# A change to a kernel

A Trainium2 kernel in raw Bass. Each change is traced through the code before it is run; then its result is given, and at the end why.

## The inputs

From the reference program:

~~~python
kernel_name = 'mk_decoder_postln_d2_seqx_r4_0848f8'
~~~

The reference program's inputs, by name, type and shape:

~~~text
x: float32 [4, 512, 256]
ctx_1024: float32 [4, 512, 256]
mask_BxSxS2_ik0: int32 [4, 512, 512]
L0_attn_W_qkv: float32 [256, 3072]
L0_attn_W_out: float32 [1024, 256]
L0_attn_b_out: float32 [256]
L0_xattn_Wq: float32 [256, 256]
L0_xattn_bq: float32 [256]
L0_xattn_Wk: float32 [256, 256]
L0_xattn_bk: float32 [256]
L0_xattn_Wv: float32 [256, 256]
L0_xattn_bv: float32 [256]
L0_xattn_rel_pos_emb: float32 [255, 16]
L0_ffn_gate_w: float32 [8, 256]
L0_ffn_w1: float32 [8, 1024, 256]
L0_ffn_w2: float32 [8, 256, 1024]
L0_ffn_w3: float32 [8, 1024, 256]
L1_attn_norm_w: float32 [4, 256]
L1_attn_W_in: float32 [4, 1024, 256]
L1_attn_conv_w: float32 [4, 512, 4]
L1_attn_conv_b: float32 [4, 512]
L1_attn_W_x: float32 [4, 96, 512]
L1_attn_W_dt: float32 [4, 512, 64]
L1_attn_b_dt: float32 [4, 512]
L1_attn_A_log: float32 [4, 512, 16]
L1_attn_D: float32 [4, 512]
L1_attn_W_out: float32 [4, 256, 512]
L1_xattn_qkv_w: float32 [768, 256]
L1_xattn_qkv_b: float32 [768]
L1_xattn_sa_out_w: float32 [256, 256]
L1_xattn_sa_out_b: float32 [256]
L1_xattn_in_proj_w: float32 [768, 256]
L1_xattn_in_proj_b: float32 [768]
L1_xattn_mha_out_w: float32 [256, 256]
L1_xattn_mha_out_b: float32 [256]
L1_xattn_lin1_w: float32 [1024, 256]
L1_xattn_lin1_b: float32 [1024]
L1_xattn_lin2_w: float32 [256, 1024]
L1_xattn_lin2_b: float32 [256]
L1_xattn_ln1_g: float32 [256]
L1_xattn_ln1_b: float32 [256]
L1_xattn_ln2_g: float32 [256]
L1_xattn_ln2_b: float32 [256]
L1_xattn_ln3_g: float32 [256]
L1_xattn_ln3_b: float32 [256]
L1_ffn_w_gate: float32 [1024, 256]
L1_ffn_w_up: float32 [1024, 256]
L1_ffn_w_down: float32 [256, 1024]
~~~

## The kernel

This version passes the check below. Parts that the changes do not touch are left out, as marked.

~~~python
import math
from contextlib import ExitStack
import concourse.bass as bass
from concourse import mybir
F32 = mybir.dt.float32
BF16 = mybir.dt.bfloat16
I32 = mybir.dt.int32
ALU = mybir.AluOpType
ACT = mybir.ActivationFunctionType
AX = mybir.AxisListType
P = 128
EXPERT = 6144
# ... lines 13 to 19 left out
LN_D, LN_N = 2, 9
AT_A, AT_B, AT_E, AT_N = 0, 32, 64, 80
OT_A, OT_B, OT_E, OT_N = 0, 8, 12, 14
LAG = 3
# ... lines 24 to 29 stand in the diff
class Count:
    def __init__(self, n, p, starts=None, order=None):
        self.n, self.p = n, p
        starts = starts or (p,)
        size = {g: e - g for g, e in zip(starts, starts[1:] + (n,))}
        at, self.at = 4 * p, {}
        for r, q, g in order or [(r, q, p) for r in range(2) for q in range(2)]:
            for u in range(g, g + size[g]):
                self.at[r, q, u] = at + u - g
            at += size[g]
        assert at == 4 * n
    def one(self, b, u):
        return b * self.p + u
    def __call__(self, b, u):
        return self.one(b, u) if u < self.p else self.at[b.r, b.p, u]
# ... lines 45 to 58 left out
class LnCount:
    turn = ((3, 0), (3, 1), (4, 0), (4, 1), (5, 0), (5, 1), (6, 0), (7, 0), (6, 1), (7, 1), (8, 0), (8, 1))
    def __call__(self, b, i):
        return b * 2 + i if i < 2 else b + 8 if i == 2 else 12 + b.r * 12 + self.turn.index((i, b.p))
def place(count, b, u, m):
    return count(b, u) % m if isinstance(b, Two) else u % m
LN = LnCount()
N_LAYER, N_BATCH, N_ITEM, N_STATE, N_STEP = 4, 4, 16, 16, 32
TURNS = ("cv0", "cv1", "cv2", "cv3", "o0", "o1", "o2", "xp", "o3", "dt0", "dt1", "dt2", "dt3",
         "z0", "z1", "z2", "z3", "t0", "t1", "xi0", "xi1", "xi2", "xi3")
O_SLOT = (10, 11, 12, 15)
CONV_SLOT = (11, 13, 17, 18)
CV_SLOT, CV_OUT = (0, 2, 3, 4, 6, 7, 8, 9), (3, 5, 8, 10)
D_SLOT = {4: 1, 5: 2, 7: 3}
Z_SLOT = (21, 23, 24, 25)
# ... lines 74 to 86 stand in the diff
LN64 = math.log(64.0)
def decoder(nc, d, out):
    B, S, D = d["x"].shape
    T = S // P
    KC = D // P
    NL = 4
    DI = 512
    NS = 16
    F = 1024
    FC = F // P
    NE = 8
    CI = DI // P
    with ExitStack() as ctx:
        def sb(name, shape, dt=F32):
            return ctx.enter_context(nc.sbuf_tensor(name, shape, dt))
        def sem(name):
            return ctx.enter_context(nc.semaphore(name))
        PS = ctx.enter_context(nc.psum_tensor("PS", [P, 8, 512], F32))
        ident = sb("ident", [P, P])
# ... lines 106 to 110 left out
        mcol = sb("mcol", [P, NL, M_N])
# ... lines 112 to 119 left out
        bst = sb("bst", [P, T, 6])
        mv = sb("mv", [P, T, 2])
        std = sb("std", [P, T])
        rstd = sb("rstd", [P, T])
# ... lines 124 to 149 left out
        slots = sb("slots", [P, 2 * T], I32)
# ... lines 151 to 167 left out
        bst_e = [sb(f"bst_e{p}", [P, T, 6]) for p in range(2)]
        mv_e = [sb(f"mv_e{p}", [P, T, 2]) for p in range(2)]
        std_e = [sb(f"std_e{p}", [P, T]) for p in range(2)]
        rstd_e = [sb(f"rstd_e{p}", [P, T]) for p in range(2)]
        AR = sb("AR", [P, ARENA])
# ... lines 173 to 201 left out
        rep = ar([P, 12, D])
# ... lines 203 to 234 left out
        mWin, mWx, mWdt, dgc = wv(0, KC, 2 * DI), wv(2048, CI, P), AR[0:64, 2560:3072], wv(3072, 16, P)
        ar = Arena(5120)
        m_xi = ar([P, CI, 515])
        m_t = ar([P, CI, 512])
        m_hn = ar([P, T, D])
# ... lines 240 to 248 left out
        R_all = ar([P, B, T, D])
# ... lines 250 to 255 left out
        assert ar.at == 34316
# ... lines 257 to 262 left out
        y_of = lambda i: m_t if i < N_ITEM - 1 else m_dl
        ar = Arena(7168)
        rep_e = ar([P, 12, D])
        e_pT0 = ar([P, 2, 4, 512])
        assert ar.at <= 15884
# ... lines 268 to 277 left out
        at_probs = ar.at
# ... lines 279 to 281 left out
        at_xt = ar.at
# ... lines 283 to 307 left out
        ld_x1, ld_cb, gathered = sem("ld_x1"), [sem(f"ld_cb{p}") for p in range(2)], [sem(f"gathered{k}") for k in range(4)]
        st_x2, ld_x2, ld_rep = sem("st_x2"), [sem(f"ld_x2{p}") for p in range(2)], sem("ld_rep")
# ... lines 310 to 312 left out
        top_ok, rank_ps, slot_ok, lists, places = (sem("top_ok"), sem("rank_ps"), sem("slot_ok"),
                                            sem("lists"), sem("places"))
        q_rnd, wred_ok = sem("q_rnd"), sem("wred_ok")
# ... lines 316 to 322 stand in the diff
        act_set = sem("act_set")
        dve_set = sem("dve_set")
        wmean_ps, wmean_ok = sem("wmean_ps"), sem("wmean_ok")
# ... lines 326 to 329 left out
        dve_own_x = sem("dve_own_x")
# ... lines 331 to 334 left out
        ln_mv, ln_std, ln_out = sem("ln_mv"), sem("ln_std"), sem("ln_out")
# ... lines 336 to 342 left out
        sh_ps, sh_ev = sem("sh_ps"), sem("sh_ev")
# ... lines 344 to 346 left out
        d_t, d_min, d_w, d_lb, d_lin, d_delta, d_du = (sem("d_t"), sem("d_min"), sem("d_w"), sem("d_lb"), sem("d_lin"),
                                                       sem("d_delta"), sem("d_du"))
        d_bb, d_dA, d_bx, d_scan, d_hc, d_y, d_dd, d_yz = (sem("d_bb"), sem("d_dA"), sem("d_bx"), sem("d_scan"),
                                                             sem("d_hc"), sem("d_y"), sem("d_dd"), sem("d_yz"))
# ... lines 351 to 367 left out
        def kmaj(a):
            return a.rearrange("(c p) n -> p c n", p=P)
# ... lines 370 to 372 left out
        winp = wv(W_INP, KC, 3 * D)
        wval, wsa, wmha = wv(W_VAL, KC, D), wv(W_SA, KC, D), wv(W_MHA, KC, D)
        wlin1, wlin2 = wv(W_LIN1, KC, F), wv(W_LIN2, FC, D)
# ... lines 376 to 389 left out
            def link(self, ins):
                self.mark(ins)
                self.wait()
# ... lines 393 to 395 left out
        def _(sp):
            sp.dma_start(rep, d["rep"].rearrange("(o r) n -> o r n", o=1).to_broadcast([P, 12, D])).then_inc(ld_const, 16)
            sp.dma_start(cols[:], d["cols"]).then_inc(ld_const, 16)
            sp.dma_start(mcol[:], d["mcol"].rearrange("l p n -> p l n")).then_inc(ld_const, 16)
            sp.dma_start(gateW[:], kmaj(d["gate_w"])).then_inc(ld_const, 16)
# ... lines 401 to 404 left out
            sp.dma_start(wqkv, kmaj(d["wqkv"])).then_inc(ld_a, 16)
            sp.dma_start(waout, kmaj(d["waout"])).then_inc(ld_b, 16)
            sp.dma_start(wbq, kmaj(d["wbq"])).then_inc(ld_b, 16)
            sp.dma_start(wbk, kmaj(d["wbk"])).then_inc(ld_b, 16)
            sp.dma_start(wbv, kmaj(d["wbv"])).then_inc(ld_b, 16)
# ... lines 410 to 413 left out
            def attention_loads(b, more):
# ... lines 415 to 420 left out
                sp.wait_ge(ln_out, LN(b, 1) * T + T)
# ... lines 422 to 425 left out
            sp.dma_start(w_raw[:, 0:4096].rearrange("p (c n) -> p c n", c=KC), kmaj(d["wgu"])).then_inc(ld_raw, 16)
            sp.dma_start(w_raw[:, 4096:6144].rearrange("p (c n) -> p c n", c=FC), kmaj(d["wdn"])).then_inc(ld_raw, 16)
# ... lines 428 to 438 left out
            with sp.Fori(1, NT_MOE // 3) as j:
                for k in range(3):
                    sp.wait_ge(x_o, j * 3 + k - 2)
                    r = expert_loads(j * 3 + k, k)
# ... lines 443 to 455 stand in the diff
            for k in range(3):
                sp.wait_ge(st_y[k], NT_MOE // 3 * 16)
            for b in range(B):
                sp.dma_start(c_b[b][:, 0], d["x1"][b].rearrange("(t p) n -> p t n", p=P)).then_inc(ld_x1, 16)
            for b in range(B):
                sp.wait_ge(ln_out, LN(b, 2) * T + T)
                sp.dma_start(d["x2"][b].rearrange("(t p) n -> p t n", p=P), R_all[:, b]).then_inc(st_x2, 16)
# ... lines 463 to 466 left out
            def c_spread(j, w):
# ... lines 468 to 470 left out
                for s in range(2):
                    n = 2 * (w % NP) + s
                    sp.dma_start(m_cb[64 * s:64 * s + 64, w % 4, :],
                                 d["cs"][j % 2][n:n + 1, :].to_broadcast([64, 512])).then_inc(ld_c[w % 4], 16)
# ... lines 475 to 478 left out
            def fill_delta(j, c):
                G = CI * j + c
                sp.wait_ge(d_delta, 2 * j + c // 2 + 1)
# ... lines 482 to 484 left out
            def fill_delta_x(j, c):
                G = CI * j + c
                sp.wait_ge(d_du, 2 * j + c // 2 + 1)
# ... lines 488 to 500 stand in the diff
                sp.dma_start(ctx_b(b), d["ctx"][b.b].rearrange("(t p) n -> p t n", p=P)).then_inc(ld_cb[b.p], 16)
            c_out(0)
            fill_delta(0, 0)
            fill_delta(0, 1)
            fill_delta_x(0, 0)
            for i in range(N_ITEM):
                l, b = i // B, i % B
                for w in range(N_STEP):
# ... lines 509 to 512 left out
                        fill_delta_x(i, FILL_DU[w])
                    if i + 1 < N_ITEM and w == 28:
                        fill_delta(i + 1, 0)
                    if i + 1 < N_ITEM and w == 31:
# ... lines 517 to 535 stand in the diff
                        sp.wait_ge(sh_ps, turn(i, "dt3") + 1)
                        weights(l + 1, "x")
                    if n == 13 and b == 0 and l > 0:
                        sp.wait_ge(sh_ps, turn(i, "o3") + 1)
                        weights(l, "out")
            sp.wait_ge(sh_ev, turn(N_ITEM, "o3") + 1)
            ctx_load(Two(0, 1))
            x2_load(Two(0, 1))
            def store(b):
                sp.wait_ge(ln_out, LN(b, LN_N - 1) * T + T)
                sp.dma_start(out[b.b].rearrange("(t p) n -> p t n", p=P), e_X[b.p]).then_inc(st_out[b.p], 16)
            for p in range(2):
                sp.wait_ge(ln_mv, LN(Two(0, p), 5) + 1)
                ctx_load(Two(1, p))
            for p in range(2):
                sp.wait_ge(ln_mv, LN(Two(0, p), 7) + 1)
                x2_load(Two(1, p))
            for r in range(B // 2):
                for p in range(2):
                    store(Two(r, p))
# ... lines 556 to 558 left out
        def _(pool):
            pool.memset(ident[:], 0.0).then_inc(const_set, 1)
# ... lines 561 to 588 left out
            pool.affine_select(out=ident[:], in_=ident[:], compare_op=ALU.not_equal, fill=1.0, base=0,
# ... lines 590 to 596 left out
            def scale(b, at, n, probs):
# ... lines 598 to 615 left out
            def conv_weights(l, c):
                for k in range(4):
                    at = M_CW + 4 * c + k
# ... lines 619 to 644 left out
            def split(j, k):
                if k == 0:
                    pool.wait_ge(d_r0, 2 * j + 1)
                    pool.tensor_tensor(m_r1, m_r0, m_h1, ALU.subtract).then_inc(d_r1, 1)
                else:
                    pool.wait_ge(d_r0, 2 * j + 2)
                    pool.tensor_tensor(m_r2, m_r1, m_h2, ALU.subtract).then_inc(d_r1, 1)
# ... lines 652 to 658 left out
            def delta(j, hf):
                h2 = slice(2 * hf, 2 * hf + 2)
                pool.wait_ge(d_lin, 2 * j + hf + 1)
                pool.tensor_tensor(m_dl[:, h2, :], m_dl[:, h2, :], m_u[hf], ALU.add).then_inc(d_delta, 1)
            def delta_x(j, hf):
                h2 = slice(2 * hf, 2 * hf + 2)
                pool.wait_ge(d_delta, 2 * j + hf + 1)
                pool.tensor_tensor(m_du[:, h2, :], m_dl[:, h2, :], m_xc[:, h2, :], ALU.mult).then_inc(d_du, 1)
            def start_of(i, w):
                j = i + 1
                if i >= 0 and j % B == B - 1 and j // B + 1 < NL and w in CONV_SLOT:
                    if w == CONV_SLOT[0]:
                        pool.wait_ge(sh_ps, turn(i, "cv3") + 1)
# ... lines 672 to 692 left out
            def weighted(W):
# ... lines 694 to 698 left out
                pool.tensor_tensor(m_HC[:, W % 3], m_H[:, W % 3, :].rearrange("p (c s) -> p c s", c=2),
                                   m_cb[:, W % 4:W % 4 + 1, :].to_broadcast([P, 2, 512]), ALU.mult).then_inc(d_hc, 1)
            def gated(i, hf):
# ... lines 702 to 706 left out
                pool.tensor_tensor(z, z, y_of(i)[:, h2, :], ALU.mult).then_inc(d_yz, 1)
            for w in range(N_STEP):
                start_of(-1, w)
            for i in range(N_ITEM):
                for w in range(N_STEP):
# ... lines 712 to 715 left out
                    if i + 1 < N_ITEM:
                        start_of(i, w)
            for hf in range(2):
                gated(N_ITEM - 1, hf)
            for r in range(B // 2):
                for p in range(2):
                    scale(Two(r, p), AT_E, 16, e_probs)
        @block.scalar
        def _(act):
# ... lines 725 to 733 left out
                act.wait_ge(tr_ps, TR(base, u) + 1)
                act.activation(dst, PS[:, 6, :].rearrange("p (t q) -> p t q", q=P)
                               if len(dst.shape) == 3 else PS[:, 6, :], ACT.Copy).then_inc(tr_a, 1)
# ... lines 737 to 743 stand in the diff
                s0, g0 = AT(b, at), GT(b, at // 4)
                def exps(i):
                    s = s0 + i
# ... lines 747 to 750 left out
                    for q in range(2):
                        ins = act.activation(probs[:, i % 4, q, :], src(i, q), ACT.Exp, scale=-1.0 if at == AT_B else 1.0,
# ... lines 753 to 761 left out
                for i in range(n + LAG):
                    if at == AT_B and i % 2 == 0:
# ... lines 764 to 766 left out
                    if i >= LAG and at != AT_B:
# ... lines 768 to 788 left out
            def attention(b, following):
                attend(b, AT_A, 32, lambda i, q: PS[:, 2 * (i % 2) + q, :], 2, probs, pT)
                for c in range(4):
                    pj(b, PJ_BK + c, b_kT[:, c, :], ACT.Identity, bias=cols[:, C_BK + c:C_BK + c + 1])
                    if c == 0:
                        ln(b, 0)
# ... lines 795 to 800 left out
                ln(b, 1)
# ... lines 802 to 836 left out
            def norm_sum(j):
                b = j % B
                if j < B:
                    act.wait_ge(ln_out, LN(b, 2) * T + T)
                else:
                    act.wait_ge(sh_ev, turn(j - 3, "o3") + 1)
                if j > 0:
                    act.wait_ge(sh_ps, turn(j - 3, "t1") + 1)
                for t in range(T):
                    ins = act.activation(m_hn[:, t, :], R_all[:, b, t, :], ACT.Square, accum_out=ss[:, t:t + 1])
# ... lines 847 to 849 left out
            def norm(j):
                b = j % B
                act.wait_ge(d_rms, j + 1)
                for t in range(T):
# ... lines 854 to 891 stand in the diff
                    if j > 0:
                        act.wait_ge(st_c, 16 * j)
                    src = taken(i, "xp")
# ... lines 895 to 897 left out
                    act.sem_inc(sh_ev, 1)
# ... lines 899 to 901 left out
                if w == 17 and j > 0:
                    act.wait_ge(d_delta, 2 * j)
                    act.wait_ge(d_yz, 2 * i)
                if 17 <= w < 21:
# ... lines 906 to 911 left out
                    act.activation(m_dl[:, c, :], src, ACT.Relu, bias=bias).then_inc(sh_ev, 1)
# ... lines 913 to 915 left out
                for hf in range(2):
# ... lines 917 to 922 left out
                    if w == 18 + 3 * hf:
                        act.wait_ge(sh_ev, turn(i, f"dt{2 * hf + 1}") + 1)
# ... lines 925 to 938 left out
            def silus(i):
                if i + 1 < N_ITEM:
                    act.wait_ge(sh_ev, turn(i, "cv3") + 1)
                    act.activation(m_xc, m_xc, ACT.Silu).then_inc(d_xc, 1)
                if i >= 0:
                    act.wait_ge(sh_ev, turn(i - 1, "z3") + 1)
                    act.activation(m_sz[i % 2], m_sz[i % 2], ACT.Silu).then_inc(d_sz, 1)
                act.preload_act_table_set("natural_log_exp_and_others")
            def taken_y(i, hf):
                if i < N_ITEM - 1 and hf == 0:
                    act.wait_ge(d_lin, 2 * (i + 2))
                if i == N_ITEM - 1:
                    act.wait_ge(d_yz, 2 * i)
                act.wait_ge(d_y, N_STEP * i + 2 * NP * (hf + 1))
                act.activation(y_of(i)[:, 2 * hf:2 * hf + 2, :], PS[:, 2 * hf:2 * hf + 2, :], ACT.Copy).then_inc(d_yc, 1)
            def decay(W):
# ... lines 955 to 960 left out
                for half in range(2):
                    at = M_A + (2 * c + half) * NP + q
                    ins = act.activation(m_dA[:, W % 4, half, 1:512], m_dlr[:, G % 2, half, 1:512], ACT.Exp,
                                         scale=mcol[:, i // B, at:at + 1])
                ins.then_inc(d_dA, 1)
            act.preload_act_table_set("natural_log_exp_and_others")
            ln(0, 2)
# ... lines 968 to 970 left out
            for w in range(N_STEP):
                start_of(-1, w)
                moved(-1, w)
                if w == 2:
# ... lines 975 to 982 stand in the diff
                decay(W)
            for i in range(N_ITEM):
                for w in range(N_STEP):
# ... lines 986 to 988 left out
                    if i + 1 < N_ITEM:
                        start_of(i, w)
                    if i + 2 < N_ITEM:
                        moved(i, w)
                    if W + 3 < N_STEP * N_ITEM:
# ... lines 994 to 996 left out
                    if i + 2 < N_ITEM:
                        opening(i, w)
            for hf in range(2):
                taken_y(N_ITEM - 1, hf)
            def ln_e(b, i):
                act.wait_ge(ln_mv, LN(b, i) + 1)
                act.activation(std_e[b.p][:], mv_e[b.p][:, :, 1], ACT.Sqrt, bias=epsc[:, 0:1]).then_inc(ln_std, 1)
# ... lines 1004 to 1026 left out
            for r in range(B // 2):
                pair = (Two(r, 0), Two(r, 1))
                ahead = (Two(r + 1, 0), Two(r + 1, 1)) if r + 1 < B // 2 else ()
# ... lines 1030 to 1073 left out
        def _(pe):
            pe.wait_ge(const_set, 22)
            pe.wait_ge(dve_set, 1)
            def tr(b, u, src, c0=0, ln=None):
# ... lines 1078 to 1080 left out
                for t in range(T):
                    if ln is not None:
                        pe.wait_ge(ln_out, LN(b, ln) * T + t + 1)
# ... lines 1084 to 1100 left out
            def attend(b, at, n, qT, kT, V, per, ot, masked, probs, pT, between=None):
# ... lines 1102 to 1133 left out
                def summed(i):
                    x = i - LAG - 4
                    if x >= 0:
                        u, c = x // 4, x % 4
                        bank = u if per == 2 else u // 2
                        if c == 0:
                            pe.wait_ge(pt_a, s0 + 4 * u + 4)
                            pe.wait_ge(pt_v, s0 + 4 * u + 4)
                            if bank >= 2:
                                pe.wait_ge(o_sb, o0 + bank - 1)
# ... lines 1144 to 1197 left out
            def attention(b, following):
# ... lines 1199 to 1221 left out
                for t in range(T):
                    for m in range(4):
                        ins = pe.transpose(PS[:, t, m * P:(m + 1) * P], b_oT[:, m, t * P:(t + 1) * P], ident[:])
# ... lines 1225 to 1230 left out
                tr(b, TR_LNB, X, ln=1)
# ... lines 1232 to 1252 left out
            def token_T(j, jj, k):
                pe.wait_ge(ld_tok[k], jj * 16 + 16)
                for c in range(KC):
                    ins = pe.transpose(PS[:, 4, c * P:(c + 1) * P], x_tok[:, k, c * P:(c + 1) * P], ident[:])
# ... lines 1257 to 1259 left out
            def expert(jj, k, last):
# ... lines 1261 to 1264 left out
                for hf in range(2):
                    for f in range(4):
                        for w, bank in ((xw1[k], 2 * hf), (xw3[k], 2 * hf + 1)):
                            for kc in range(KC):
                                f0 = (4 * hf + f) * P
                                ins = pe.matmul(PS[:, bank, f * P:(f + 1) * P], w[:, kc, f0:f0 + P], x_T[:, kc, :],
# ... lines 1271 to 1282 left out
                for k in range(3):
                    expert(j, k, False)
            for k in range(3):
# ... lines 1286 to 1328 stand in the diff
                        ins = pe.matmul(bank, mWx[:, c, :], m_xc[:, c, :], start=c == 0, stop=c == CI - 1)
                    if w == 14:
                        ins.then_inc(sh_ps, 1)
# ... lines 1332 to 1342 stand in the diff
                    t = O_SLOT.index(w)
                    bank = free(i, f"o{t}")
                    if t == 0:
                        pe.wait_ge(d_yz, 2 * i)
                        pe.wait_ge(ld_wo, ((i - 1) // B + 1) * 16)
                    for c in range(CI):
                        ins = pe.matmul(bank[:, 0:D], m_sz[(i - 1) % 2][:, c, t * P:(t + 1) * P], mWout[:, c, :],
                                        start=c == 0, stop=c == CI - 1)
                    ins.then_inc(sh_ps, 1)
            def spread(W):
# ... lines 1353 to 1357 left out
                for s in range(2):
                    ins = pe.matmul(PS[64 * s:64 * s + 64, 6, :], sel[64:128, 2 * q + s:2 * q + s + 1].to_broadcast([64, 64]),
# ... lines 1360 to 1366 left out
            def add_up(W):
                i, w = W // N_STEP, W % N_STEP
                c, q = w // NP, w % NP
                pe.wait_ge(d_hc, W + 1)
                for half in range(2):
# ... lines 1372 to 1377 stand in the diff
                start_of(-1, w)
                opening(-1, w)
            spread(0)
            for i in range(N_ITEM):
                for w in range(N_STEP):
                    W = N_STEP * i + w
                    if W + 1 < N_STEP * N_ITEM:
# ... lines 1385 to 1391 left out
                    if i + 1 < N_ITEM:
# ... lines 1393 to 1395 left out
                    if i + 2 < N_ITEM:
                        opening(i, w)
            for W in range(N_STEP * N_ITEM - 2, N_STEP * N_ITEM):
                add_up(W)
            for w in O_SLOT:
                end_of(N_ITEM, w)
            pe.wait_ge(sh_ev, turn(N_ITEM, "o3") + 1)
# ... lines 1403 to 1405 left out
            def quantised(pair, p):
                b = pair[p]
                pe.wait_ge(f_tr, b.b + 1)
                for c in range(KC):
                    for t in range(T):
                        ins = pe.transpose(PS[:, 6 + c, t * P:(t + 1) * P], f_q[b.p][:, t, c * P:(c + 1) * P], ident[:])
# ... lines 1412 to 1426 left out
            def down(pair, k):
                n = pair[0].r * 8 + k
                pe.wait_ge(f_hq, n + 1)
                for c in range(FC):
                    ins = pe.transpose(PS[:, 4 + c // 4, (c % 4) * P:(c % 4 + 1) * P],
                                       f_h[:, n % 4, c * P:(c + 1) * P], ident[:])
# ... lines 1433 to 1460 left out
            pe.wait_ge(ld_e, 96)
# ... lines 1462 to 1508 left out
        def _(v):
# ... lines 1510 to 1531 left out
            def ln(b, i, own, buf, g=None, beta=None):
                for t in range(T):
                    ins = v.bn_stats(bst[:, t, :], buf[:, t, :])
                own.link(ins)
                settle()
                for t in range(T):
                    ins = v.bn_aggr(mv[:, t, :], bst[:, t, :])
                ins.then_inc(ln_mv, 1)
                v.wait_ge(ln_std, LN(b, i) + 1)
                own.link(v.reciprocal(rstd[:], std[:]))
                if g is None:
                    for t in range(T):
                        v.tensor_scalar(buf[:, t, :], buf[:, t, :], mv[:, t, 0:1], rstd[:, t:t + 1],
                                        ALU.subtract, ALU.mult).then_inc(ln_out, 1)
                else:
                    for t in range(T):
                        ins = v.scalar_tensor_tensor(out=buf[:, t, :], in0=buf[:, t, :], scalar=mv[:, t, 0:1],
                                                     in1=rep[:, g, :], op0=ALU.subtract, op1=ALU.mult)
                    own.link(ins)
                    for t in range(T):
                        v.scalar_tensor_tensor(out=buf[:, t, :], in0=buf[:, t, :], scalar=rstd[:, t:t + 1],
                                               in1=rep[:, beta, :], op0=ALU.mult, op1=ALU.add).then_inc(ln_out, 1)
                v.wait_ge(ln_out, LN(b, i) * T + T)
            def attend(b, at, n, own, per, ot, zero_key, out_T, masked, pT):
# ... lines 1556 to 1563 left out
                def inverse_of(k):
                    if 0 <= k < n:
# ... lines 1566 to 1572 left out
                        v.reciprocal(rden[:, k % 4, :], src[:, k % 4, :]).then_inc(den_ok, 1)
# ... lines 1574 to 1616 left out
            def attention(b):
# ... lines 1618 to 1630 left out
                for t in range(T):
                    src = tm_wait(b, TM_BV + t)
                    v.tensor_tensor(b_V[:, t, :].rearrange("p (h n) -> p h n", n=32)[:, :, 0:16],
                                    src[:, 0:D].rearrange("p (h n) -> p h n", n=16),
                                    rep[:, R_BBV, :].rearrange("p (h n) -> p h n", n=16), ALU.add).then_inc(tm_ev, 1)
# ... lines 1636 to 1701 left out
                v.tensor_copy(slots[:], r_f[:].rearrange("p k t -> p (k t)")).then_inc(slot_ok, 1)
# ... lines 1703 to 1717 left out
            def over_tiles(a):
                return a[:, 0:NE - 1].rearrange("p (o e) -> p o e", o=1).to_broadcast([P, NT_MOE, NE - 1])
            jb = l_j[:].rearrange("p (j o) -> p j o", o=1).to_broadcast([P, NT_MOE, NE - 1])
# ... lines 1721 to 1724 left out
            own.link(v.tensor_tensor(l_r[:], l_j[:], l_r[:], ALU.subtract))
# ... lines 1726 to 1729 left out
            def per_pair(a):
                return a.rearrange("p (o e) -> p o e", o=1).to_broadcast([P, B * 2 * T, NE - 1])
            pairs = s_all[:].rearrange("p b n -> p (b n)")
            own.link(v.tensor_scalar(l_gap[:], l_n[:, 0:NE - 1], float(P), -float(CAP), ALU.mult, ALU.add))
            own.link(v.tensor_tensor(s_hit[:], pairs.rearrange("p (n o) -> p n o", o=1).to_broadcast([P, B * 2 * T, NE - 1]),
# ... lines 1735 to 1743 left out
            for i, (raw, _) in enumerate(parts):
# ... lines 1745 to 1749 left out
            own.link(v.reciprocal(wscale[:, 0:3], wmean[:, 0:3]))
# ... lines 1751 to 1771 left out
            v.wait_ge(st_x1, B * 16)
            v.wait_ge(scattered, B * 2 * T * 16)
            own = Own(v, dve_own_x, 0, 0)
# ... lines 1775 to 1782 stand in the diff
                    for t in range(T):
                        ins = v.scalar_tensor_tensor(out=R_all[:, b, t, :], in0=c_b[b][:, 1 + k, t, :],
                                                     scalar=r_w[:, b, k * T + t:k * T + t + 1],
# ... lines 1786 to 1794 stand in the diff
                v.wait_ge(d_t, 2 * j + hf + 1)
                v.tensor_scalar(ts, ts, 1.0 / 64.0, None, ALU.min).then_inc(d_min, 1)
            def step(W):
                i, w = W // N_STEP, W % N_STEP
# ... lines 1799 to 1804 left out
                v.tensor_tensor(PS[:, 4:6, :], m_dur[:, G % 2],
                                PS[:, 6:7, :].to_broadcast([P, 2, 512]), ALU.mult).then_inc(d_bx, 1)
                if i > 0 and w - 1 in O_SLOT:
                    residual(i, O_SLOT.index(w - 1))
# ... lines 1809 to 1815 left out
            def residual(i, t):
                v.wait_ge(sh_ps, turn(i, f"o{t}") + 1)
                r = R_all[:, (i - 1) % B, t, :]
# ... lines 1819 to 1825 stand in the diff
                    if i + 1 < N_ITEM and w in (19, 22):
                        capped(i + 1, w // 22)
                    if w == 13 and i + 2 < N_ITEM:
                        inverse(i + 2)
            for t in range(T):
                residual(N_ITEM, t)
            own = Own(v, dve_own_e, 0, 0)
            def bias_e(row):
                return rep_e[:, row:row + 1, :].to_broadcast([P, T, D])
            def ln_a(b, i, buf):
                for t in range(T):
                    ins = v.bn_stats(bst_e[b.p][:, t, :], buf[:, t, :])
                own.link(ins)
                for t in range(T):
                    ins = v.bn_aggr(mv_e[b.p][:, t, :], bst_e[b.p][:, t, :])
                ins.then_inc(ln_mv, 1)
            def ln_b(b, i, buf, g=None, beta=None):
                m, rs = mv_e[b.p], rstd_e[b.p]
                v.wait_ge(ln_std, LN(b, i) + 1)
                own.link(v.reciprocal(rs[:], std_e[b.p][:]))
                if g is None:
                    for t in range(T):
                        v.tensor_scalar(buf[:, t, :], buf[:, t, :], m[:, t, 0:1], rs[:, t:t + 1],
                                        ALU.subtract, ALU.mult).then_inc(ln_out, 1)
                else:
                    for t in range(T):
                        ins = v.scalar_tensor_tensor(out=buf[:, t, :], in0=buf[:, t, :], scalar=m[:, t, 0:1],
                                                     in1=rep_e[:, g, :], op0=ALU.subtract, op1=ALU.mult)
                    own.link(ins)
                    for t in range(T):
                        v.scalar_tensor_tensor(out=buf[:, t, :], in0=buf[:, t, :], scalar=rs[:, t:t + 1],
                                               in1=rep_e[:, beta, :], op0=ALU.mult, op1=ALU.add).then_inc(ln_out, 1)
            def done(b, i):
                v.wait_ge(ln_out, LN(b, i) * T + T)
# ... lines 1860 to 1866 left out
            def quantised(b):
# ... lines 1868 to 1870 left out
                own.link(v.reciprocal(f[:, :, 1], f[:, :, 0]))
# ... lines 1872 to 1906 left out
            def values_e(b):
                for t in range(T):
                    src = tm_wait(b, TM_EV + t)
                    v.tensor_tensor(s_V[b.p][:, t, :], src[:, 0:D], rep_e[:, R_INBV, :], ALU.add).then_inc(tm_ev, 1)
            v.wait_ge(ld_rep, 16)
# ... lines 1912 to 1996 left out
def kernel(**a):
# ... lines 1998 to 2013 left out
    rep = np.stack([g["L0_attn_b_out"], g["L0_xattn_bv"], g[L1 + "sa_out_b"], g[L1 + "ln1_g"], g[L1 + "ln1_b"],
# ... lines 2015 to 2053 left out
~~~

## The check

Each version is built for the chip and then run in the instruction-level simulator with its race detector on. The run must end, and the outputs must be finite and agree with the reference within bounds. A version can fail by a data race, a semaphore race, a deadlock, NaN or inf, wrong values, a read of memory that it has not written, or a refusal by the build. The simulator fills memory that was never written with NaN and refuses most reads of bytes that still belong to an earlier tile.

## Change 1, to the kernel above

~~~diff
--- before.py
+++ after.py
@@ -24,6 +24,7 @@
 F_LAG = 2
 Q_WIDE = 1
 BUSY = (1, 2, 1)
+FIRST_BUSY = 4
 class Two:
     def __init__(self, r, p):
         self.r, self.p, self.b = r, p, 2 * r + p
@@ -74,13 +75,20 @@
 EARLY = 26
 NP = 8
 FILL_DL, FILL_DU = {8: 2, 16: 3}, {3: 1, 11: 2, 19: 3}
+FIRST_TURNS = ("cv0", "cv1", "cv2", "cv3", "z0", "z1", "z2", "z3", "xp", "dt0", "dt1", "dt2", "dt3",
+               "t0", "t1", "xi0", "xi1", "xi2", "xi3")
+FIRST_Z, FIRST_T = (9, 10, 11, 12), 20
 def turns_of(i):
+    if i == -1:
+        return list(FIRST_TURNS)
     return [x for x in TURNS if (x[0] == "o" and 0 < i) or (x[0] in "cdz" and -1 <= i < N_ITEM - 1)
             or (x == "xp" and -1 <= i < N_ITEM - 1) or (x[0] in "tx" and x != "xp" and i + 2 < N_ITEM)]
 def turn(i, name):
     return sum(len(turns_of(k)) for k in range(-2, i)) + turns_of(i).index(name)
 (R_ABO, R_BBV, R_SAB, R_L1G, R_L1B, R_INBV, R_MHAB, R_L2G, R_L2B, R_LIN2B, R_L3G, R_L3B) = range(12)
 C_VB, C_QB, C_KB, C_L1B, C_BQ, C_BK, C_POS, C_N = 0, 2, 4, 6, 14, 18, 22, 26
+def bank_of(i, name):
+    return 7 if i >= 0 else turn(i, name) % 4
 M_CW, M_CB, M_DTB, M_D, M_NW, M_A, M_N = 0, 16, 20, 24, 28, 30, 94
 ARENA = 47116
 ROUND = 1.5 * 2.0 ** 23
@@ -316,7 +324,7 @@
         x_tp, x_tv, x_gu, x_si, x_hd, x_o, x_ev = (sem("x_tp"), sem("x_tv"), sem("x_gu"), sem("x_si"),
                                                    sem("x_hd"), sem("x_o"), sem("x_ev"))
         ld_e = sem("ld_e")
-        ld_win = sem("ld_win")
+        ld_win, ld_wz = sem("ld_win"), sem("ld_wz")
         ld_wx = sem("ld_wx")
         ld_wo = sem("ld_wo")
         const_set = sem("const_set")
@@ -443,13 +451,16 @@
                     sp.dma_start(x_tok[:, k, :], tile128(d["xs"], r)).then_inc(ld_tok[k], 16)
             def weights(l, what):
                 if what == "in":
-                    sp.dma_start(mWin, kmaj(d["m_win"][l])).then_inc(ld_win, 16)
+                    sp.dma_start(mWin[:, :, 0:DI], kmaj(d["m_win"][l])[:, :, 0:DI]).then_inc(ld_win, 16)
+                if what == "gate":
+                    sp.dma_start(mWin[:, :, DI:2 * DI], kmaj(d["m_win"][l])[:, :, DI:2 * DI]).then_inc(ld_wz, 16)
                 if what == "x":
                     sp.dma_start(mWx, kmaj(d["m_wx"][l])).then_inc(ld_wx, 16)
                     sp.dma_start(mWdt, d["m_wdt"][l]).then_inc(ld_wdt, 16)
                 if what == "out":
                     sp.dma_start(mWout, kmaj(d["m_wout"][l])).then_inc(ld_wo, 16)
             weights(0, "in")
+            weights(0, "gate")
             weights(0, "x")
             sp.wait_ge(x_o, NT_MOE)
             weights(0, "out")
@@ -488,13 +499,11 @@
                 if G >= 2:
                     sp.wait_ge(d_bx, NP * (G - 1))
                 both_states(m_dur, fl_du, m_du, c, G % 2)
-            def e_loads():
-                sp.dma_start(winp, kmaj(d["winp"])).then_inc(ld_e, 16)
-                sp.dma_start(wval, kmaj(d["wval"])).then_inc(ld_e, 16)
-                sp.dma_start(wsa, kmaj(d["wsa"])).then_inc(ld_e, 16)
-                sp.dma_start(wmha, kmaj(d["wmha"])).then_inc(ld_e, 16)
-                sp.dma_start(wlin1, kmaj(d["wlin1"])).then_inc(ld_e, 16)
-                sp.dma_start(wlin2, kmaj(d["wlin2"])).then_inc(ld_e, 16)
+            def e_loads(w):
+                for at, name, to in ((3, "winp", winp), (6, "wval", wval), (7, "wsa", wsa), (9, "wmha", wmha),
+                                     (13, "wlin1", wlin1), (17, "wlin2", wlin2)):
+                    if at == w:
+                        sp.dma_start(to, kmaj(d[name])).then_inc(ld_e, 16)
             def x2_load(b):
                 sp.dma_start(c_x(b), d["x2"][b.b].rearrange("(t p) n -> p t n", p=P)).then_inc(ld_x2[b.p], 16)
             def ctx_load(b):
@@ -517,19 +526,25 @@
                         fill_delta(i + 1, 1)
                         fill_delta_x(i + 1, 0)
                     n = w // 2 if w % 2 else -1
-                    if w == 28 and (i + 1) % B == B - 1 and l + 1 < NL:
+                    if w == 2 and (i + 1) % B == B - 1 and l + 1 < NL:
+                        sp.wait_ge(sh_ps, turn(i - 1, "xi3") + 1)
+                        weights(l + 1, "in")
+                    if w == 29 and (i + 1) % B == B - 1 and l + 1 < NL:
                         sp.wait_ge(sh_ps, turn(i, "z3") + 1)
-                        weights(l + 1, "in")
-                    if n == 1 and i == N_ITEM - 1:
-                        sp.wait_ge(d_delta, 2 * N_ITEM)
-                        sp.wait_ge(sh_ps, turn(i - 1, "z3") + 1)
-                        e_loads()
-                        sp.wait_ge(st_x2, 16 * B)
-                        ctx_load(Two(0, 0))
-                        x2_load(Two(0, 0))
-                    if w == 12 and i == N_ITEM - 1:
-                        sp.wait_ge(d_yz, 2 * i)
-                        sp.dma_start(rep_e, d["rep"].rearrange("(o r) n -> o r n", o=1).to_broadcast([P, 12, D])).then_inc(ld_rep, 16)
+                        weights(l + 1, "gate")
+                    if i == N_ITEM - 1:
+                        if w == 3:
+                            sp.wait_ge(d_delta, 2 * N_ITEM)
+                            sp.wait_ge(sh_ps, turn(i - 1, "z3") + 1)
+                        e_loads(w)
+                        if w == 20:
+                            sp.wait_ge(st_x2, 16 * B)
+                            ctx_load(Two(0, 0))
+                        if w == 23:
+                            x2_load(Two(0, 0))
+                        if w == 26:
+                            sp.wait_ge(d_yz, 2 * i)
+                            sp.dma_start(rep_e, d["rep"].rearrange("(o r) n -> o r n", o=1).to_broadcast([P, 12, D])).then_inc(ld_rep, 16)
                     if n == 11 and i + 1 < N_ITEM:
                         c_out(i + 1)
                     if n == 12 and (i + 1) % B == B - 1 and l + 1 < NL:
@@ -737,7 +752,7 @@
             def pj(b, u, dst, func=ACT.Copy, scale=1.0, bias=0.0):
                 act.wait_ge(pj_ps, PJ(b, u) + 1)
                 act.activation(dst, PS[:, place(PJ, b, u, 4), :], func, bias=bias, scale=scale).then_inc(pj_ev, 1)
-            def ln(b, i):
+            def ln(b, i, std=std, mv=mv):
                 act.wait_ge(ln_mv, LN(b, i) + 1)
                 act.activation(std[:], mv[:, :, 1], ACT.Sqrt, bias=epsc[:, 0:1]).then_inc(ln_std, 1)
             def attend(b, at, n, src, per, probs, pT):
@@ -854,38 +869,40 @@
                     act.activation(m_hn[:, t, :], R_all[:, b, t, :], ACT.Copy, scale=rms[:, t:t + 1]).then_inc(d_hn, 1)
             def taken(i, name):
                 act.wait_ge(sh_ps, turn(i, name) + 1)
-                return PS[:, 7, :]
+                return PS[:, bank_of(i, name), :]
             def xi_out(i, c):
                 src = taken(i, f"xi{c}")
                 act.activation(m_xi[:, c, 3:515], src, ACT.Copy).then_inc(sh_ev, 1)
             def opening(i, w):
                 j = i + 2
-                if w == 11:
+                if w == (8 if i == -1 else 11):
                     norm_sum(j)
-                if w == 25:
+                if w == (21 if i == -1 else 25):
                     norm(j)
             def moved(i, w):
                 j = i + 2
-                if w in (27, 28):
-                    c = w - 27
+                k = w - (FIRST_T + 2 if i == -1 else EARLY + 1)
+                if k in (0, 1):
+                    c = k
                     src = taken(i, f"t{c}")
                     at = M_NW + c
                     act.activation(m_hT[:, c, :], src, ACT.Copy, scale=mcol[:, j // B, at:at + 1]).then_inc(sh_ev, 1)
-                if 29 <= w < 32:
-                    xi_out(i, w - 29)
+                if 2 <= k < (6 if i == -1 else 5):
+                    xi_out(i, k - 2)
             def last_xi(i):
                 xi_out(i, 3)
             def start_of(i, w):
                 j = i + 1
                 l = j // B
-                if w == 0:
+                if w == 0 and i != 0:
                     last_xi(i - 1)
                 if w in CV_OUT:
                     c = CV_OUT.index(w)
                     src = taken(i, f"cv{c}")
                     act.activation(m_xc[:, c, :], src, ACT.Identity, bias=mcol[:, l, M_CB + c:M_CB + c + 1]).then_inc(sh_ev, 1)
-                if w - 1 in Z_SLOT:
-                    c = Z_SLOT.index(w - 1)
+                slots, late = (Z_SLOT, 1) if i >= 0 else (FIRST_Z, 2)
+                if w - late in slots:
+                    c = slots.index(w - late)
                     src = taken(i, f"z{c}")
                     act.activation(m_sz[j % 2][:, c, :], src, ACT.Copy).then_inc(sh_ev, 1)
                 if w == 15:
@@ -975,8 +992,9 @@
                     ln(1, 2)
                 if w == 10:
                     silus(-1)
-                if w in (11, 12):
-                    ln(w - 9, 2)
+                if w == 11:
+                    ln(2, 2)
+                    ln(3, 2, std_e[0], mv_e[0])
                 opening(-1, w)
             act.preload_act_table_set("natural_log_exp_and_others")
             for W in range(3):
@@ -1286,43 +1304,47 @@
                 expert(NT_MOE // 3 - 1, k, k == 2)
             pe.wait_ge(x_ev, NT_MOE)
             def free(i, name):
-                if turn(i, name):
-                    pe.wait_ge(sh_ev, turn(i, name))
-                return PS[:, 7, :]
+                n = turn(i, name) if i >= 0 else turn(i, name) - 3
+                if n > 0:
+                    pe.wait_ge(sh_ev, n)
+                return PS[:, bank_of(i, name), :]
             def project_in(c, bank):
                 for k in range(KC):
                     ins = pe.matmul(bank, mWin[:, k, c * P:(c + 1) * P], m_hT[:, k, :], start=k == 0, stop=k == KC - 1)
                 return ins
             def opening(i, w):
                 j = i + 2
-                if w in (26, 27):
-                    bank = free(i, f"t{w - 26}")
+                k = w - (FIRST_T if i == -1 else EARLY)
+                if k in (0, 1):
+                    bank = free(i, f"t{k}")
                     for t in range(T):
-                        if w == 26:
+                        if k == 0:
                             pe.wait_ge(d_hn, j * T + t + 1)
-                        ins = pe.transpose(bank[:, t * P:(t + 1) * P], m_hn[:, t, (w - 26) * P:(w - 25) * P], ident[:])
+                        ins = pe.transpose(bank[:, t * P:(t + 1) * P], m_hn[:, t, k * P:(k + 1) * P], ident[:])
                     ins.then_inc(sh_ps, 1)
-                if 28 <= w < 32:
-                    bank = free(i, f"xi{w - 28}")
+                if 2 <= k < 6:
+                    bank = free(i, f"xi{k - 2}")
+                    pe.wait_ge(sh_ev, turn(i, "t1") + 1)
                     pe.wait_ge(ld_win, (j // B + 1) * 16)
-                    project_in(w - 28, bank).then_inc(sh_ps, 1)
+                    project_in(k - 2, bank).then_inc(sh_ps, 1)
             def start_of(i, w):
                 j = i + 1
                 l = j // B
                 if w in CV_SLOT:
                     c, half = CV_SLOT.index(w) // 2, CV_SLOT.index(w) % 2
-                    bank = PS[:, 7, :]
+                    bank = PS[:, bank_of(i, f"cv{c}"), :]
                     if half == 0:
-                        bank = free(i, f"cv{c}")
+                        free(i, f"cv{c}")
+                        pe.wait_ge(sh_ev, turn(i - 1, f"xi{c}") + 1)
                         pe.wait_ge(d_dg, l * CI + c + 1)
                     for k in (2 * half, 2 * half + 1):
                         ins = pe.matmul(bank, dgc[:, 4 * c + k, :], m_xi[:, c, k:k + 512], start=k == 0, stop=k == 3)
                     if half:
                         ins.then_inc(sh_ps, 1)
                 if w in (13, 14):
-                    bank = PS[:, 7, :]
+                    bank = PS[:, bank_of(i, "xp"), :]
                     if w == 13:
-                        bank = free(i, "xp")
+                        free(i, "xp")
                         pe.wait_ge(d_xc, j + 1)
                         pe.wait_ge(ld_wx, (l + 1) * 16)
                     for c in (2 * w - 26, 2 * w - 25):
@@ -1332,11 +1354,14 @@
                 if 16 <= w < 20:
                     c = w - 16
                     bank = free(i, f"dt{c}")
+                    pe.wait_ge(sh_ev, turn(i, "xp") + 1)
                     pe.wait_ge(ld_wdt, (l + 1) * 16)
                     pe.matmul(bank, mWdt[:, c * P:(c + 1) * P], m_r0[0:64, :], start=True, stop=True).then_inc(sh_ps, 1)
-                if w in Z_SLOT:
-                    c = Z_SLOT.index(w)
+                slots = Z_SLOT if i >= 0 else FIRST_Z
+                if w in slots:
+                    c = slots.index(w)
                     bank = free(i, f"z{c}")
+                    pe.wait_ge(ld_wz, (l + 1) * 16)
                     project_in(CI + c, bank).then_inc(sh_ps, 1)
             def end_of(i, w):
                 if w in O_SLOT:
@@ -1372,6 +1397,10 @@
                     ins = pe.matmul(PS[64 * half:64 * half + 64, c, :], fold, m_HC[:, W % 3, half, :],
                                     start=False, stop=q == NP - 1)
                 ins.then_inc(d_y, 1)
+            pe.wait_ge(ld_win, 16)
+            pe.wait_ge(ln_mv, LN(0, 2) + 1)
+            for _ in range(FIRST_BUSY):
+                pe.matmul(PS[:, 4, :], ident[:], mWin[:, 0, 0:512], start=True, stop=True)
             for w in range(EARLY, N_STEP):
                 opening(-2, w)
             for w in range(N_STEP):
@@ -1775,8 +1804,7 @@
             def inverse(j):
                 v.wait_ge(d_ss, j + 1)
                 v.reciprocal(rms[:], rms[:]).then_inc(d_rms, 1)
-            v.memset(m_xi[:, :, 0:3], 0.0)
-            for b in range(B):
+            def joined(b, bst=bst, mv=mv):
                 v.wait_ge(ld_x1, B * 16)
                 v.wait_ge(gathered[b], 2 * T * 16)
                 for k in range(2):
@@ -1786,9 +1814,30 @@
                                                      in1=c_b[b][:, 0, t, :] if k == 0 else R_all[:, b, t, :],
                                                      op0=ALU.mult, op1=ALU.add)
                     own.link(ins)
-                ln(b, 2, own, R_all[:, b])
-                if b == 0:
-                    inverse(0)
+                for t in range(T):
+                    ins = v.bn_stats(bst[:, t, :], R_all[:, b, t, :])
+                own.link(ins)
+                for t in range(T):
+                    ins = v.bn_aggr(mv[:, t, :], bst[:, t, :])
+                ins.then_inc(ln_mv, 1)
+            def normed(b, std=std, rstd=rstd, mv=mv):
+                v.wait_ge(ln_std, LN(b, 2) + 1)
+                own.link(v.reciprocal(rstd[:], std[:]))
+                for t in range(T):
+                    v.tensor_scalar(R_all[:, b, t, :], R_all[:, b, t, :], mv[:, t, 0:1], rstd[:, t:t + 1],
+                                    ALU.subtract, ALU.mult).then_inc(ln_out, 1)
+                v.wait_ge(ln_out, LN(b, 2) * T + T)
+            v.memset(m_xi[:, :, 0:3], 0.0)
+            joined(0)
+            normed(0)
+            inverse(0)
+            joined(1)
+            normed(1)
+            joined(2)
+            joined(3, bst_e[0], mv_e[0])
+            inverse(1)
+            normed(2)
+            normed(3, std_e[0], rstd_e[0], mv_e[0])
             own.link(v.memset(m_dA[:, :, :, 0:1], 0.0))
             def capped(j, hf):
                 ts = m_du[:, 2 * hf:2 * hf + 2, :]
@@ -1819,7 +1868,6 @@
                 v.tensor_tensor(r, PS[:, 7, 0:D], r, ALU.add).then_inc(sh_ev, 1)
             for hf in range(2):
                 capped(0, hf)
-            inverse(1)
             for i in range(N_ITEM):
                 for w in range(N_STEP):
                     step(N_STEP * i + w)
~~~

### Trace

1. Hunks in order.
 - Constants: `FIRST_BUSY = 4`, `FIRST_TURNS`, `FIRST_Z`, `FIRST_T`; `turns_of(-1)` gets its own order; new `bank_of`.
 - New semaphore `ld_wz`; `weights` splits mWin into columns 0:512 and 512:1024.
 - SP: `e_loads(w)` spread over w = 3..17; ctx_load, x2_load and rep_e moved later; "in" reload at w == 2, "gate" at w == 29.
 - ACT: `ln` gains std/mv arguments; `taken` uses `bank_of`; opening/moved/z slots differ for i == -1; ln(3,2) uses std_e[0], mv_e[0].
 - PE: `free` waits turn-3 for i < 0; added sh_ev and ld_wz waits; four matmuls into PSUM bank 4.
 - DVE: `joined`/`normed` replace `ln(b, 2, ...)`; `inverse(1)` moved earlier.

2. Turn numbers. turns_of(-2) has t0, t1, xi0..xi3, so 0..5. FIRST_TURNS has 19 names, and the old list for i = -1 also had 4+1+4+4+2+4 = 19. So cv0..3 = 6..9, z0..3 = 10..13, xp = 14, dt0..3 = 15..18, t0, t1 = 19, 20, xi0..3 = 21..24, and item 0 still begins at 25. Banks are turn % 4: cv0 is 2, z2 is 0, xp is 2, xi0..3 are 1, 2, 3, 0. All later totals are unchanged.

3. Does PE issue in that order? For i = -1: cv at w 0..9, z at 9..12, xp at 13, 14, dt at 16..19, t0 at 20, t1 at 21, xi at 22..25. At w = 9 the second half of cv3 precedes z0 inside `start_of`. The order matches.
 ACT: xi3 of -2 at w 0, cv at 3, 5, 8, 10, z at 11..14, xp at 15, dt at 17..20, t0 at 22, t1 at 23, xi at 24..27. `last_xi(-1)` is skipped by `i != 0`, since xi3 goes out at w = 27. Each name is evicted once, in turn order.

4. Bank reuse. `free` waits sh_ev >= turn-3, which is the eviction of turn-4, the earlier user of that bank. Example: xp (14) waits 11, so z0 (10) has left bank 2; xi3 (24) waits 21, so t1 (20) has left bank 0. At i = 0, cv0 waits 25 in full and uses bank 7. The first users, turns 0..3, wait nothing, but `pe.wait_ge(x_ev, NT_MOE)` stands before them, and the expert evictions of banks 0..3 feed the outputs it counts.

5. The full-serial wait had also carried data dependences. Is each restored?
 - xi reads m_hT: `pe.wait_ge(sh_ev, turn(i, "t1") + 1)` covers it.
 - cv reads m_xi: wait on xi{c}+1, so 3 for cv0 of item -1.
 - dt reads m_r0: wait on xp+1 = 15.
 - z reads m_hT: z0 waits 7, above t1+1 = 2.
 - xp reads m_xc: the d_xc wait stays.
 Overwrites: ACT writes m_hT for j = 1 only after sh_ps >= 20, and PE issued all z of j = 0 before; the Trainium skill states that matmuls complete in program order. m_xi is rewritten after sh_ps >= 22, with every cv earlier. These close.

6. Weights. "in" columns are read only by xi (c < 4), the gate columns only by z (CI + c). At i = 2, w = 2, SP waits turn(1,"xi3")+1, the last layer-0 xi (j = 3). The next xi, j = 4, waits ld_win >= 32. At w = 29 SP waits turn(2,"z3")+1; z for j = 4 waits ld_wz >= 32. Both first halves load before the x_o wait, so item -1 can get ld_wz >= 16. No cycle: PE reaches step 31 of item 1 without SP's step 2 load.

7. The busy matmuls read ident (const_set waited) and mWin[:, 0, 0:512], the "in" half, after `ld_win` 16. Output is fp32, 512 columns, one bank. LN(0,2)+1 = 9, and ln_mv comes from DVE alone. Bank 4 was used by token transposes, evicted before the x_ev count. The next printed writer is DVE `PS[:, 4:6, :]` in step(0), whose other input PS 6 is written later by PE. Legal and ordered.

8. DVE sequence: joined 0, normed 0, inverse 0, joined 1, normed 1, joined 2, joined 3, inverse 1, normed 2, normed 3. ln_mv counts reach 9, 10, 11, 12; ACT takes 9, 10, then 11 and 12 at w = 11. mv for b = 2 is not overwritten by b = 3, which uses bst_e[0], mv_e[0], each its own `sb` tensor of the same shape. normed(3) reads std_e[0] after ln_std >= 12, written by ACT. Writing std for b = 2 needs ln_mv >= 11, which follows normed(1) and its ln_out wait. `settle()` is dropped; its body is left out, but bn_stats to bn_aggr keeps `own.link`, the same pairing ln_a uses.

9. Does `inverse(1)` before normed(2) deadlock? It needs d_ss >= 2 from ACT norm_sum(1) at w = 8, which needs ln_out for b = 1 (done) and cv2 from PE. ACT waits for ln_mv 12 only at w = 11, and joined(3) precedes inverse(1). ACT norm(1) at w = 21 needs d_rms >= 2, now earlier than capped(0). SP's x2 stores need normed(3), which needs ACT w = 11 and weights SP has already sent. No cycle.

10. Does m_sz, now written at ACT w = 11 before ln(3,2), share bytes with c_b still being read? The placement lines are left out. Visible sizes hint otherwise: from 34316 to ARENA 47116 are 12800 words, and four c_b of [P, 3, T, D] take 12288; R_all and the item buffers lie below. Nothing printed shows an overlap.

11. Last item: e_loads fires once at each of 3, 6, 7, 9, 13, 17, so ld_e reaches 96. The guards at w = 3 precede all six in SP order. ctx_load keeps st_x2, x2_load follows it, and rep_e keeps d_yz. Consumers wait ld_e and ld_rep.

12. Banks 0..3 then become the y accumulators, and `add_up` uses start=False, so a hidden opener (probably by D_SLOT) starts each bank. For item 0 it must follow ACT's reads of xi0..xi3 in banks 1, 2, 3, 0. `free(0, "cv0")` waits sh_ev >= 25 in step 0, which covers openers from step 1 on, such as c = 1..3 at w = 4, 5, 7. An opener of bank 0 placed ahead of that wait would collide with xi3's eviction. Its lines are left out. add_up(0) itself needs d_hc, behind ACT's decay(0), which is queued after xi3.

13. The printed lines give no fault. The riskiest access is the reuse of bank 0 from xi3 by item 0's accumulator, closed by the wait of 25 in `free(0, "cv0")` unless the hidden opener comes earlier; a data race is the leading alternative. Forecast: it passes.

Verdict before the run: it passes the check (chance of passing: 69 in 100).

### Result

The version passed the check. It also gave the right result on a Trainium2 chip.

## Why change 1 passed

A near version failed with a data race:

~~~text
RaceCondition: Single-core race (core 0)
WRITE(AR) without proper synchronization with prior op WRITE(AR) which is DVE instruction #1995, but this WRITE is only synchronized with DVE instructions through #1993. The current op is SDMA packets on HWDGE queue of SP (qSPDynamicHW) engines 0,1,2,3,4,5,6,7,8,9,10,11,12,13,14,15 (#142 on engine 0).
Prior Instruction I-24639 : DVE Memset out=[dt.float32@AR_set+34316:[[47116, 128], [512, 8]]] mode=Const constant=0  update:S[dve_own_x]++1
[cut]
~~~

From that version to this one:

~~~diff
--- before.py
+++ after.py
@@ -1325,4 +1325,5 @@
                 if 2 <= k < 6:
                     bank = free(i, f"xi{k - 2}")
+                    pe.wait_ge(sh_ev, turn(i, "t1") + 1)
                     pe.wait_ge(ld_win, (j // B + 1) * 16)
                     project_in(k - 2, bank).then_inc(sh_ps, 1)
@@ -1335,4 +1336,5 @@
                     if half == 0:
                         free(i, f"cv{c}")
+                        pe.wait_ge(sh_ev, turn(i - 1, f"xi{c}") + 1)
                         pe.wait_ge(d_dg, l * CI + c + 1)
                     for k in (2 * half, 2 * half + 1):
@@ -1353,4 +1355,5 @@
                     c = w - 16
                     bank = free(i, f"dt{c}")
+                    pe.wait_ge(sh_ev, turn(i, "xp") + 1)
                     pe.wait_ge(ld_wdt, (l + 1) * 16)
                     pe.matmul(bank, mWdt[:, c * P:(c + 1) * P], m_r0[0:64, :], start=True, stop=True).then_inc(sh_ps, 1)
@@ -1826,5 +1829,4 @@
                 v.wait_ge(ln_out, LN(b, 2) * T + T)
             v.memset(m_xi[:, :, 0:3], 0.0)
-            own.link(v.memset(m_dA[:, :, :, 0:1], 0.0))
             joined(0)
             normed(0)
@@ -1837,4 +1839,5 @@
             normed(2)
             normed(3, std_e[0], rstd_e[0], mv_e[0])
+            own.link(v.memset(m_dA[:, :, :, 0:1], 0.0))
             def capped(j, hf):
                 ts = m_du[:, 2 * hf:2 * hf + 2, :]
~~~

The near version broke in the reuse of the arena AR, just before the item loop. The message puts the memset at `AR_set+34316` with `[512, 8]`: eight single columns, 512 apart. That matches `m_dA[:, :, :, 0:1]` with its 4 × 2 blocks.

An SP DMA writes the same bytes, likely `sp.dma_start(c_b[b][:, 0], d["x1"]...)`; the message does not name it. No printed wait of SP before those loads is raised by this memset, so they are ordered only after earlier DVE work: through #1993, while the memset is #1995.

The near version issued the memset ahead of `joined(0)`, before DVE had waited for the loads. The passing version keeps `own.link(v.memset(m_dA[:, :, :, 0:1], 0.0))` after `normed(3, ...)`. By then each `joined(b)` has passed `v.wait_ge(ld_x1, B * 16)` and `v.wait_ge(gathered[b], 2 * T * 16)`. All four x1 loads have landed, and DVE has read c_b before the columns become m_dA. The three PE waits that also differ are on `sh_ev`; they order PE after ACT's evictions, not this memset against an SP DMA, and the message says nothing of them.

The deciding rule comes from the message: two writes of the same bytes need an ordering. The Trainium skill on DMA supplies the other half: only the full completion count means that the data has landed.

The trace in hindsight. The forecast was right. No step decided the place that broke nearby: the move of DVE work around the m_dA memset.

Step 10 is false: "R_all and the item buffers lie below". The message puts the memset of m_dA at AR+34316, so that item buffer starts at 34316 and not below it. The step tested m_sz alone, on placement lines left out, and missed m_dA.

Step 6 is too narrow where it says that the "in" columns are read only by xi: the four `FIRST_BUSY` matmuls read `mWin[:, 0, 0:512]` too, as step 7 says. PE issues them before every xi, so the reload still follows them and the conclusion of step 6 stands.

Step 13 ranked the bank 0 opener as the main risk. The passing run settles that doubt in the simulator, and the chip run gave the right result. Step 12 rested on left-out lines for that opener.

The turn numbers, the LN counts 9 to 12 and the sh_ev values hold on recount.

To carry over. When work that consumes DMA-loaded buffers is reordered near the start of a phase that reuses one arena, check that each memset of an aliasing buffer still follows the waits for those loads and the last reads of their data.
